# A change to a kernel

A Trainium2 kernel in raw Bass. Each change is traced through the code before it is run; then its result is given, and at the end why.

## The inputs

From the reference program:

~~~python
kernel_name = 'mk_xattn_seq_d2_seqx_r8_e36e69'
~~~

The reference program's inputs, by name, type and shape:

~~~text
x: float32 [64, 128, 128]
ctx_1024: float32 [64, 77, 128]
mask_Bx1xSxS2_fk0: float32 [64, 1, 128, 77]
L0_xattn_Wq: float32 [128, 128]
L0_xattn_bq: float32 [128]
L0_xattn_Wk: float32 [128, 128]
L0_xattn_bk: float32 [128]
L0_xattn_Wv: float32 [128, 128]
L0_xattn_bv: float32 [128]
L0_xattn_Wo: float32 [128, 128]
L0_xattn_bo: float32 [128]
L0_xattn_gamma: float32 [128]
L0_xattn_beta: float32 [128]
L1_xattn_attn_norm_w: float32 [128]
L1_xattn_to_qkv_w: float32 [128, 3072]
L1_xattn_to_out_w: float32 [1024, 128]
L1_xattn_persist_mem: float32 [16, 16, 64]
L1_xattn_mem_pool_norm_w: float32 [128]
L1_xattn_to_mem_tokens_w: float32 [128, 128]
L1_xattn_ff_norm_w: float32 [128]
L1_xattn_ff_w1: float32 [128, 682]
L1_xattn_ff_b1: float32 [682]
L1_xattn_ff_w2: float32 [341, 128]
L1_xattn_ff_b2: float32 [128]
~~~

## The kernel

This version passes the check below. Parts that the changes do not touch are left out, as marked.

~~~python
from contextlib import ExitStack
from functools import partial
import numpy as np
import concourse.bass as bass
from concourse import mybir
ALU = mybir.AluOpType
ACT = mybir.ActivationFunctionType
F32 = mybir.dt.float32
BF16 = mybir.dt.bfloat16
F32R = mybir.dt.float32r
AX_X = mybir.AxisListType.X
B, S, D = 64, 128, 128
S2 = 77
H = 16
HD0 = D // H
GROUP = 4
DH = 64
INNER = H * DH
PAIRS = H // 2
SEG = 64
NSEG = S // SEG
NPM, NM = 16, 16
PRE = 1 + NPM
VROW = HD0 + 1
KEYS = SEG + PRE
VW = DH + 1
DFF = 341
FCH = 3
FROWS = [128, 128, DFF - 256]
LN_EPS, RMS_EPS = 1e-5, 1.1920929e-07
CLAMP = 50.0
BANK = 512
NEG = -1e30
CHUNKS = 4
QK = ("q0", "k0", "q1", "k1")
def banks(ctx, nc, psum, stage, first_bank, n_banks, tasks, same_bank=()):
    names = [t[0] for t in tasks]
    steps_on = [n > 0 and name not in same_bank for n, name in enumerate(names)]
    place = [sum(steps_on[:n + 1]) % n_banks for n in range(len(names))]
    fills = [ctx.enter_context(nc.semaphore(f"{stage}_bank{first_bank + n}_filled")) for n in range(n_banks)]
    def in_bank_of(task):
        n = names.index(task)
        users = [m for m in range(len(names)) if place[m] == place[n]]
        return users, users.index(n)
    def at(task):
        return psum[:, first_bank + place[names.index(task)], :]
    def fill(task):
        return fills[place[names.index(task)]]
    def is_filled(task, seq):
        users, position = in_bank_of(task)
        return fill(task), seq * len(users) + (position + 1)
    def is_free(task, seq):
        users, position = in_bank_of(task)
        _, read, k, per_seq = tasks[users[position - 1]]
        if position > 0:
            return read, seq * per_seq + k
        return read, 0 if first(seq) else seq * per_seq + (k - per_seq)
    return at, fill, is_filled, is_free
def steps(semaphore, *names):
    return semaphore, lambda name, seq: seq * len(names) + (names.index(name) + 1)
def wait(eng, signal_count):
    signal, count = signal_count
    if not (isinstance(count, int) and count <= 0):
        eng.wait_ge(signal, count)
def passed(eng, signal):
    eng.sem_inc(signal, 1)
def first(seq):
    return isinstance(seq, int) and seq == 0
def build(nc, seq_pack, mask_t, ctx_in, cross_pack, cols_pack, rows_pack, to_qkv_w, to_out_w, persist_mem, to_mem_tokens_w, ff_w1, ff_w2,
          c_rope, c_tables, c_select, out):
    with ExitStack() as ctx:
        def sb(name, shape, dt=F32):
            return ctx.enter_context(nc.sbuf_tensor(name, shape, dt))
        def sem(name):
            return ctx.enter_context(nc.semaphore(name))
        psum = ctx.enter_context(nc.psum_tensor("psum", [128, 8, BANK], F32))
        memv_dram = nc.dram_tensor("memv_dram", (B, INNER), F32, kind="Internal").ap()
        cross_w = sb("cross_w", [128, 5 * D + GROUP])
        wq, wk, wv, wo, ident = (cross_w[:, D * n:D * (n + 1)] for n in range(5))
        wqkv = sb("wqkv", [D, 3 * INNER])
        wqkv_hi, wqkv_lo = (sb(n, [D, 3 * INNER], F32R) for n in ("wqkv_hi", "wqkv_lo"))
        wout = sb("wout", [128, PAIRS, D])
        wmem = sb("wmem", [D, D])
        w1 = sb("w1", [D, 2 * DFF])
        w2 = sb("w2", [128, FCH, D])
        cols = sb("cols", [128, 6 + 2 * FCH])
        BQ, BK, BV, NW, PW, FW = range(6)
        ff_bias = cols[:, 6:].rearrange("p (a c) -> p a c", a=2)
        half_bg = sb("half_bg", [128, FCH])
        rows = sb("rows", [128, 4, D])
        bo_rep, ga_rep, be_rep, b2_rep = (rows[:, n, :] for n in range(4))
        ident_b = sb("ident_b", [128, 128], BF16)
        rope = sb("rope", [128, 2, DH])
        headmask = cross_w[:, 5 * D:]
        causal_b = sb("causal_b", [128, SEG], BF16)
        select_b = sb("select_b", [128, H, KEYS], BF16)
        shift_b = sb("shift_b", [128, S], BF16)
        seq_in = sb("seq_in", [128, S + S2 + D])
        xT, ctxT, x_sb = seq_in[:, 0:S], seq_in[:, S:S + S2], seq_in[:, S + S2:]
        maskT = sb("maskT", [S2, S])
        wT = sb("wT", [S2, S])
        xb = sb("xb", [S, D])
        q0T = sb("q0T", [D, S])
        k0T = sb("k0T", [D, S2])
        kmask = sb("kmask", [D, GROUP, S2])
        v0 = sb("v0", [S2, H, VROW])
        z0 = sb("z0", [S2, H, S])
        rden0 = sb("rden0", [S, H])
        c0 = sb("c0", [S, D])
        c0T = sb("c0T", [D, S])
        r0 = sb("r0", [S, D])
# ... lines 112 to 142 left out
        HALF = (S2 + 1) // 2
# ... lines 144 to 163 left out
        zeros_set = sem("zeros_set")
# ... lines 165 to 167 left out
        setup_pe, setup_act, setup_dve, setup_pool = sem("setup_pe"), sem("setup_act"), sem("setup_dve"), sem("setup_pool")
        memv_stored = sem("memv_stored")
        dve_passed, pool_passed, sp_passed = sem("dve_passed"), sem("pool_passed"), sem("sp_passed")
        inputs_in = sem("inputs_in")
        wT_ready = sem("wT_ready")
        xb_ready = sem("xb_ready")
        k0_ready = sem("k0_ready")
        qkv0_ready = sem("qkv0_ready")
        kmask_ready = sem("kmask_ready")
        z_ready = sem("z_ready")
        clip_ready = sem("clip_ready")
        exp0_ready = sem("exp0_ready")
        c0_ready = sem("c0_ready")
        c0T_ready = sem("c0T_ready")
        var0_ready, rstd0_ready = sem("var0_ready"), sem("rstd0_ready")
# ... lines 183 to 211 left out
        sT_ready = sem("sT_ready")
        tanh_step = sem("tanh_step")
        silu_ready = sem("silu_ready")
        out_ready = sem("out_ready")
        out_stored = sem("out_stored")
        cross_at, cross_fill, cross_filled, cross_free = banks(ctx, nc, psum, "cross", 0, 2, [
            ("qkv", qkv0_ready, 1, 1), *[(f"score{t}", z_ready, t + 1, 4) for t in range(4)],
            ("pv", c0_ready, 1, 1), ("c0T", c0T_ready, 1, 1), ("wo", r_ready, 1, 1)])
        self_at, self_fill, self_filled, self_free = banks(ctx, nc, psum, "self", 2, 4, [
            ("xnT", xnT_lo_ready, 1, 1), ("q0", rope_ready, 1, 4), ("k0", rope_ready, 2, 4), ("v0", v_ready, 1, 2),
            ("q1", rope_ready, 3, 4), ("k1", rope_ready, 4, 4),
            *[(f"{name}T", q_ready if name[0] == "q" else k_ready, int(name[1]) + 1, 2) for name in QK],
            ("v1", v_ready, 2, 2),
# ... lines 225 to 241 left out
        CROSS_WEIGHTS_IN, WEIGHTS_IN = 16 * len(cross_loads), 16 * len(weight_loads)
        chunk = [slice(HALF * k // CHUNKS, HALF * (k + 1) // CHUNKS) for k in range(CHUNKS)]
        def columns(name):
            lo = INNER * (name[0] == "k") + BANK * int(name[1])
            return slice(lo, lo + BANK)
        block = ctx.enter_context(nc.Block())
        def pipeline(eng, body, rest_of_setup=lambda: None):
            body(0, None, None)
            rest_of_setup()
            body(1, 0, None)
            body(2, 1, 0)
            with eng.Fori(1, B - 2) as i:
                body(i + 2, i + 1, i)
            body(None, B - 1, B - 2)
            body(None, None, B - 1)
        @block.sync
        def _(sp):
            for dst, src in cross_loads:
                sp.dma_start(dst, src).then_inc(cross_w_in, 16)
            def rest_of_setup():
                sp.dma_start(wqkv[:], to_qkv_w).then_inc(wqkv_in, 16)
                for k, tokens in enumerate(chunk):
                    for half in range(2):
                        n = min(tokens.stop, S2 - HALF * half) - tokens.start
                        lo = HALF * half + tokens.start
                        sp.dma_start(ctx_all[B * half:B * (half + 1), tokens.start:tokens.start + n, :],
                                     ctx_in[:, lo:lo + n, :]).then_inc(ctx_all_in[k], 16)
                for dst, src in weight_loads:
                    sp.dma_start(dst, src).then_inc(w_in, 16)
                sp.wait_ge(zeros_set, 3)
                for s in range(NSEG):
                    sp.dma_start(vall[s][SEG + 1:KEYS, 0:H * VW].rearrange("n (h w) -> n h w", h=H)[:, :, 0:DH],
                                 persist_mem.rearrange("h n d -> n h d")).then_inc(pm_v_in, 16)
            def store(f):
                sp.wait_ge(out_ready, f + 1)
                passed(sp, sp_passed)
                sp.dma_start(out[bass.ds(f, 1), :, :].rearrange("b s d -> (b s) d"), out_sb[:]).then_inc(out_stored, 16)
            def body(c, a, f):
                if c is not None:
                    if not first(c):
                        wait(sp, cross_filled("qkv", c - 1))
                        passed(sp, sp_passed)
                    wait(sp, (xb_ready, c))
                    passed(sp, sp_passed)
                    wait(sp, (wT_ready, c))
                    passed(sp, sp_passed)
                    sp.dma_start(seq_in[:], seq_pack[bass.ds(c, 1), :, :].rearrange("b p n -> (b p) n")).then_inc(inputs_in, 16)
                    sp.dma_start(maskT[:], mask_t[bass.ds(c, 1), :, :].rearrange("b k s -> (b k) s")).then_inc(inputs_in, 16)
                if a is not None:
                    if first(a):
                        sp.wait_ge(setup_act, 4)
                        sp.dma_start(memv_dram, memv[:]).then_inc(memv_stored, 16)
                        sp.wait_ge(memv_stored, 16)
                    else:
                        wait(sp, self_filled("pv3", a - 1))
                        passed(sp, sp_passed)
                    for s in range(NSEG):
                        sp.dma_start(vall[s][SEG:SEG + 1, 0:H * VW].rearrange("n (h w) -> n h w", h=H)[:, :, 0:DH],
                                     memv_dram[bass.ds(a, 1), :].rearrange("b (h d) -> b h d", h=H)).then_inc(memv_in, 16)
                if f is not None and not first(f):
                    store(f - 1)
            pipeline(sp, body, rest_of_setup)
            store(B - 1)
            sp.wait_ge(out_stored, 16 * B)
        @block.gpsimd
        def _(pool):
            nc.gpsimd.memset(nhalf[:], -0.5).then_inc(nhalf_set, 1)
            for t in (*vall, half_gate, tanh_gate):
                nc.gpsimd.memset(t[:], 0.0).then_inc(zeros_step, 1)
            nc.gpsimd.memset(v0[:], 1.0).then_inc(zeros_set, 1)
            pool.wait_ge(zeros_step, 4)
            for s in range(NSEG):
                nc.gpsimd.memset(vall[s][:, 0:H * VW].rearrange("n (h w) -> n h w", h=H)[:, :, DH:VW], 1.0).then_inc(zeros_step, 1)
            pool.wait_ge(zeros_step, 6)
            for s in range(NSEG):
                mem_col = vall[s][SEG:SEG + 1, 0:H * VW].rearrange("n (h w) -> n h w", h=H)[:, :, DH:VW]
                nc.gpsimd.memset(mem_col, float(NM)).then_inc(zeros_set, 1)
            pool.wait_ge(setup_dve, 1)
            def body(c, a, f):
                def rotated(name):
                    pool.wait_ge(rope_ready, a * 4 + (QK.index(name) + 1))
                    sl = columns(name)
                    nc.gpsimd.tensor_tensor(ra[:, sl], ra[:, sl], rb[:, sl], ALU.add).then_inc(rot_ready, 1)
                def clamped(t):
                    lim = CLAMP * float(HD0) ** 0.5
                    zt = z0[:, 4 * t:4 * t + 4, :]
                    pool.wait_ge(z_ready, c * 4 + (t + 1))
                    passed(pool, pool_passed)
                    nc.gpsimd.tensor_scalar(zt, zt, lim, -lim, ALU.min, ALU.max).then_inc(clip_ready, 1)
                if c is not None:
                    pool.wait_ge(k0_ready, c + 1)
                    nc.gpsimd.tensor_tensor(kmask[:], headmask.unsqueeze(2).broadcast_to([D, GROUP, S2]),
                                            k0T[:].unsqueeze(1).broadcast_to([D, GROUP, S2]), ALU.mult).then_inc(kmask_ready, 1)
                if f is not None:
                    pool.wait_ge(ms1_ready, f + 1)
                    nc.gpsimd.tensor_tensor(st1[:, 2:3], st1[:, 0:1], nhalf[:], ALU.pow).then_inc(rms1_ready, 1)
                if a is not None:
                    if first(a):
                        pool.wait_ge(setup_dve, 4)
                        nc.gpsimd.tensor_tensor(pool_st[:, 1:2], pool_st[:, 0:1], nhalf[0:B, :], ALU.pow).then_inc(setup_pool, 1)
                    for name in QK:
                        rotated(name)
# ... lines 344 to 346 left out
                if a is not None:
                    if first(a):
                        pool.wait_ge(setup_act, 3)
                    else:
                        wait(pool, self_filled("score3", a - 1))
                    mk = memk[:, bass.ds(a, 1), :].rearrange("p b c -> p c b").unsqueeze(2).broadcast_to([128, PAIRS, NSEG, 1])
                    nc.gpsimd.tensor_copy(kall[:, :, :, SEG:SEG + 1], mk).then_inc(memk_ready, 1)
                if f is not None:
                    pool.wait_ge(gate_ready, f + 1)
                    wait(pool, (sT_ready, f))
                    nc.gpsimd.tensor_tensor(ug[:], tanh_gate[:], half_gate[:], ALU.mult).then_inc(tanh_step, 1)
                    pool.wait_ge(tanh_step, f + 1)
                    nc.gpsimd.tensor_tensor(ug[:], ug[:], half_gate[:], ALU.add).then_inc(silu_ready, 1)
                if c is not None:
                    pool.wait_ge(inputs_in, c * 32 + 32)
                    wait(pool, (xn_ready, c))
                    nc.gpsimd.tensor_tensor(xb[:], x_sb[:], bo_rep[:], ALU.add).then_inc(xb_ready, 1)
                    if first(c):
                        pool.wait_ge(wqkv_hi_ready, 1)
                        nc.gpsimd.tensor_tensor(wqkv_lo[:], wqkv[:], wqkv_hi[:].bitcast(F32), ALU.subtract).then_inc(wqkv_lo_ready, 1)
                if a is not None:
                    pool.wait_ge(xn_ready, a + 1)
                    wait(pool, (x1_ready, a))
                    passed(pool, pool_passed)
                    nc.gpsimd.tensor_scalar(y_keep[:], y[:], 1.0, 0.0, ALU.mult, ALU.add).then_inc(ykeep_ready, 1)
                if f is not None:
                    pool.wait_ge(x1_ready, f + 1)
                    wait(pool, (out_ready, f))
                    nc.gpsimd.tensor_tensor(x1b[:], x1[:], b2_rep[:], ALU.add).then_inc(x1b_ready, 1)
                if c is not None:
                    pool.wait_ge(var0_ready, c + 1)
                    nc.gpsimd.tensor_tensor(st0[:, 3:4], st0[:, 2:3], nhalf[:], ALU.pow).then_inc(rstd0_ready, 1)
                    pool.wait_ge(ms0_ready, c + 1)
                    nc.gpsimd.tensor_tensor(st0[:, 6:7], st0[:, 4:5], nhalf[:], ALU.pow).then_inc(rms0_ready, 1)
            pipeline(pool, body)
        @block.scalar
        def _(act):
            copy = lambda out, in_, **k: nc.scalar.activation(out, in_, ACT.Copy, **k)
            bank = lambda n: psum[:, n, :]
            act.wait_ge(nhalf_set, 1)
            nc.scalar.activation(table_in[:], nhalf[0:1, :], ACT.Exp)
            act.wait_ge(cross_w_in, CROSS_WEIGHTS_IN)
            act.wait_ge(setup_dve, 1)
            act.wait_ge(zeros_set, 3)
            def rest_of_setup():
                act.wait_ge(w_in, WEIGHTS_IN)
                for n in range(FCH):
                    nc.scalar.mul(half_bg[0:FROWS[n], n:n + 1], ff_bias[0:FROWS[n], 1, n:n + 1], 0.5)
            def memory_tokens():
                act.wait_ge(setup_pe, 3)
                copy(pool_nT[:], bank(6)[:, 0:B], scale=cols[:, PW:PW + 1]).then_inc(setup_act, 1)
                act.wait_ge(setup_pe, 4)
                copy(memT[:], bank(7)[:, 0:B]).then_inc(setup_act, 1)
                act.wait_ge(setup_pe, 5)
                copy(memk[:].rearrange("p b c -> p c b"), bank(6).rearrange("p (c b) -> p c b", c=PAIRS))
                copy(memv[:, 0:BANK], bank(7)[0:B, :], scale=float(NM)).then_inc(setup_act, 1)
                act.wait_ge(setup_pe, 6)
                copy(memv[:, BANK:2 * BANK], bank(6)[0:B, :], scale=float(NM))
                pk = bank(7)[:, 0:PAIRS * NPM].rearrange("p (c n) -> p c n", c=PAIRS)
# ... lines 406 to 408 left out
            def body(c, a, f):
                def values(t):
                    wait(act, self_filled(f"v{t}", a))
                    for s in range(NSEG):
                        dst = vall[s][0:SEG, VW * 8 * t:VW * 8 * (t + 1)].rearrange("n (h w) -> n h w", h=8)[:, :, 0:DH]
                        last = copy(dst, self_at(f"v{t}")[SEG * s:SEG * (s + 1), :].rearrange("n (h d) -> n h d", h=8))
                    last.then_inc(v_ready, 1)
                def turned(t):
                    wait(act, self_filled(f"q{t}T", a))
                    copy(qT[:, 4 * t:4 * t + 4, :].rearrange("p c i -> p (c i)"), self_at(f"q{t}T")).then_inc(q_ready, 1)
                def heads(t):
                    wait(act, ff_filled(f"oT{t}", f))
                    copy(oT[:, 4 * t:4 * t + 4, :].rearrange("p c s -> p (c s)"), ff_at(f"oT{t}")).then_inc(oT_ready, 1)
                def exp_cross(t):
                    act.wait_ge(clip_ready, c * 4 + (t + 1))
                    zt = z0[:, 4 * t:4 * t + 4, :]
                    nc.scalar.activation(zt, zt, ACT.Exp, scale=float(HD0) ** -0.5).then_inc(exp0_ready, 1)
                if a is not None:
                    wait(act, self_filled("xnT", a))
                    copy(xnT_hi[:], self_at("xnT")[:, 0:S], scale=cols[:, NW:NW + 1]).then_inc(xnT_hi_ready, 1)
                if f is not None:
                    heads(0)
                    heads(1)
                if c is not None:
                    wait(act, cross_filled("qkv", c))
                    p = cross_at("qkv")
                    wait(act, (kmask_ready, c))
                    nc.scalar.activation(k0T[:], p[:, S:S + S2], ACT.Identity, bias=cols[:, BK:BK + 1]).then_inc(k0_ready, 1)
                    nc.scalar.activation(q0T[:], p[:, 0:S], ACT.Identity, bias=cols[:, BQ:BQ + 1])
                    copy(v0[:, :, 0:HD0], p[0:S2, 256:384].rearrange("k (h d) -> k h d", h=H)).then_inc(qkv0_ready, 1)
                if f is not None:
                    wait(act, ff_filled("hnT", f))
                    copy(hnT[:], ff_at("hnT")[:, 0:S], scale=cols[:, FW:FW + 1]).then_inc(hnT_ready, 1)
                if c is not None:
                    act.wait_ge(inputs_in, c * 32 + 32)
                    wait(act, (z_ready, c * 4))
                    copy(wT[:], maskT[:], scale=0.5, bias=0.5).then_inc(wT_ready, 1)
                if c is not None and first(c):
                    act.wait_ge(wqkv_in, 16)
                    copy(wqkv_hi[:], wqkv[:]).then_inc(wqkv_hi_ready, 1)
                if a is not None:
# ... lines 450 to 452 left out
                if f is not None:
                    wait(act, ff_filled("gate", f))
                    for n in range(FCH):
                        m = FROWS[n]
# ... lines 457 to 469 left out
                if c is not None:
                    wait(act, cross_filled("c0T", c))
                    copy(c0T[:], cross_at("c0T")[:, 0:S]).then_inc(c0T_ready, 1)
                if a is not None:
                    act.wait_ge(shift_filled, a + 1)
                    copy(shift_b[0:2 * H, :], shift_at[0:2 * H, :]).then_inc(shift_ready, 1)
                    for t in range(4):
                        wait(act, self_filled(f"score{t}", a))
                        nc.scalar.activation(probs[:, 4 * t:4 * t + 4, :].rearrange("k n i -> k (n i)"),
                                             self_at(f"score{t}")[0:KEYS, :], ACT.Exp, scale=float(DH) ** -0.5).then_inc(probs_ready, 1)
            pipeline(act, body, rest_of_setup)
        @block.vector
        def _(dve):
            V = nc.vector
            def then(ins, steps_of, name, seq):
                semaphore, done = steps_of
                ins.then_inc(semaphore, 1)
                wait(dve, (semaphore, done(name, seq)))
            dve.wait_ge(cross_w_in, CROSS_WEIGHTS_IN)
            dve.wait_ge(setup_pe, 1)
            V.tensor_tensor(bo_rep[:], psum[:, 2, 256:256 + D], bo_rep[:], ALU.add).then_inc(setup_dve, 1)
            dve.wait_ge(zeros_set, 3)
            V.memset(ctx_all[B:2 * B, S2 - HALF:HALF, :], 0.0).then_inc(ctx_sums_step, 1)
            dve.wait_ge(ctx_sums_step, 1)
            def sum_tokens(k):
                dve.wait_ge(ctx_all_in[k], 32)
                V.reduce_sum(ctx_sums[:, k, :], ctx_all[:, chunk[k], :].rearrange("p s d -> p d s"), AX_X).then_inc(ctx_sums_step, 1)
            sum_tokens(0)
            sum_tokens(1)
            def rest_of_setup():
                sum_tokens(3)
                dve.wait_ge(ctx_sums_step, CHUNKS + 1)
                V.reduce_sum(ctx_sums[:, CHUNKS, :], ctx_sums[:, 0:CHUNKS, :].rearrange("p s d -> p d s"), AX_X).then_inc(setup_dve, 1)
                dve.wait_ge(w_in, WEIGHTS_IN)
            def context_means():
                dve.wait_ge(setup_pe, 2)
                V.tensor_scalar(pool_n[:, 0, :], psum[0:B, 7, 0:D], 1.0 / S2, None, ALU.mult).then_inc(setup_dve, 1)
                dve.wait_ge(setup_dve, 3)
                V.tensor_tensor_reduce(out=pool_n[:, 1, :], in0=pool_n[:, 0, :], in1=pool_n[:, 0, :], scale=1.0 / D, scalar=RMS_EPS,
                                       op0=ALU.mult, op1=ALU.add, accum_out=pool_st[:, 0:1]).then_inc(setup_dve, 1)
            def normalised_means():
                dve.wait_ge(setup_pool, 1)
                V.tensor_scalar(pool_n[:, 2, :], pool_n[:, 0, :], pool_st[:, 1:2], None, ALU.mult).then_inc(setup_dve, 1)
            def cast_tables():
                V.tensor_copy(ident_b[:], ident[:])
                V.tensor_copy(causal_b[:], stage2[:, 0:SEG])
                V.tensor_copy(shift_b[:], stage2[:, 2 * SEG:2 * SEG + S])
                V.tensor_copy(select_b[:].rearrange("p n k -> p (n k)"), stage[:]).then_inc(consts_cast, 1)
            def body(c, a, f):
                def rotary(name):
                    wait(dve, self_filled(name, a))
                    sl = columns(name)
                    p = self_at(name).rearrange("n (h d) -> n h d", h=8)
                    V.tensor_tensor(ra[:, sl].rearrange("n (h d) -> n h d", h=8), p,
                                    rope[:, 0, :].unsqueeze(1).broadcast_to([S, 8, DH]), ALU.mult)
                    p = self_at(name).rearrange("n (h e t) -> n h e t", h=8, t=2)[:, :, :, ::-1]
                    V.tensor_tensor(rb[:, sl].rearrange("n (h e t) -> n h e t", h=8, t=2), p,
                                    rope[:, 1, :].rearrange("n (e t) -> n e t", t=2).unsqueeze(1).broadcast_to([S, 8, DH // 2, 2]),
                                    ALU.mult).then_inc(rope_ready, 1)
                def masked(t):
                    wait(dve, cross_filled(f"score{t}", c))
                    V.tensor_tensor(z0[:, 4 * t:4 * t + 4, :], cross_at(f"score{t}")[0:S2, :].rearrange("k (h q) -> k h q", h=4),
                                    wT[:].unsqueeze(1).broadcast_to([S2, 4, S]), ALU.mult).then_inc(z_ready, 1)
                def context():
                    wait(dve, cross_filled("pv", c))
                    p = cross_at("pv")[:, 0:H * VROW].rearrange("n (h w) -> n h w", h=H)
                    then(V.reciprocal(rden0[:].unsqueeze(2), p[:, :, HD0:VROW]), cross_steps, "rden0", c)
                    if not first(c):
                        wait(dve, cross_filled("c0T", c - 1))
                    V.tensor_tensor(c0[:].rearrange("n (h d) -> n h d", h=H), p[:, :, 0:HD0],
                                    rden0[:].unsqueeze(2).broadcast_to([S, H, HD0]), ALU.mult).then_inc(c0_ready, 1)
                def normalised(t):
                    wait(dve, self_filled(f"pv{t}", a))
                    p = self_at(f"pv{t}")[:, 0:4 * VW].rearrange("n (h w) -> n h w", h=4)
                    then(V.reciprocal(rden1[:, 4 * t:4 * t + 4].unsqueeze(2), p[:, :, DH:VW]), self_steps, f"rden{t}", a)
                    V.tensor_tensor(o[:].rearrange("i (f n h) d -> i f h n d", f=2, h=2)[:, t // 2, t % 2, :, :], p[:, :, 0:DH],
                                    rden1[:, 4 * t:4 * t + 4].unsqueeze(2).broadcast_to([S, 4, DH]), ALU.mult).then_inc(o_ready, 1)
                if a is not None:
                    dve.wait_ge(xnT_hi_ready, a + 1)
                    V.scalar_tensor_tensor(out=xnT_lo[:], in0=self_at("xnT")[:, 0:S], scalar=cols[:, NW:NW + 1],
                                           in1=xnT_hi[:].bitcast(F32), op0=ALU.mult, op1=ALU.subtract).then_inc(xnT_lo_ready, 1)
                    rotary("q0")
                    if first(a):
                        context_means()
                if f is not None:
                    wait(dve, ff_filled("out", f))
                    dve.wait_ge(ykeep_ready, f + 1)
                    wait(dve, (x1b_ready, f))
                    V.tensor_tensor(x1[:], ff_at("out")[:, 0:D], y_keep[:], ALU.add).then_inc(x1_ready, 1)
                    dve.wait_ge(x1_ready, f + 1)
                    V.tensor_tensor_reduce(out=x1sq[:], in0=x1[:], in1=x1[:], scale=1.0 / D, scalar=RMS_EPS, op0=ALU.mult, op1=ALU.add,
# ... lines 561 to 565 left out
                if f is not None:
                    if not first(f):
                        wait(dve, ff_filled("hnT", f - 1))
                    dve.wait_ge(rms1_ready, f + 1)
                    V.tensor_scalar(hn[:], x1[:], st1[:, 2:3], None, ALU.mult).then_inc(hn_ready, 1)
                if a is not None:
                    rotary("q1")
# ... lines 573 to 642 left out
        def _(pe):
# ... lines 644 to 647 left out
            def rest_of_setup():
                pe.wait_ge(w_in, WEIGHTS_IN)
                pe.wait_ge(wqkv_lo_ready, 1)
            def context_means():
                pe.wait_ge(setup_dve, 2)
                mm(bank(7)[0:B, 0:D], stage2[:, SEG:2 * SEG], ctx_sums[:, CHUNKS, :]).then_inc(setup_pe, 1)
            def memory_tokens():
                pe.wait_ge(setup_dve, 5)
                nc.tensor.transpose(bank(6)[:, 0:B], pool_n[:, 2, :], ident[0:B, 0:B]).then_inc(setup_pe, 1)
                pe.wait_ge(setup_act, 1)
                mm(bank(7)[:, 0:B], wmem[:], pool_nT[:]).then_inc(setup_pe, 1)
                pe.wait_ge(setup_act, 2)
                for n in range(PAIRS):
                    mm(bank(6)[:, B * n:B * (n + 1)], wqkv[:, INNER + 128 * n:INNER + 128 * (n + 1)], memT[:])
                mm(bank(7)[0:B, :], memT[:], wqkv[:, 2 * INNER:2 * INNER + BANK]).then_inc(setup_pe, 1)
                pe.wait_ge(setup_act, 3)
                mm(bank(6)[0:B, :], memT[:], wqkv[:, 2 * INNER + BANK:3 * INNER])
# ... lines 665 to 669 left out
            def body(c, a, f):
                def project(name):
                    lo = INNER * "qkv".index(name[0]) + BANK * int(name[1])
                    wait(pe, self_free(name, a))
                    w = slice(lo, lo + BANK)
                    mm(self_at(name), xnT_hi[:], wqkv_hi[:, w], stop=False)
                    mm(self_at(name), xnT_hi[:], wqkv_lo[:, w], start=False, stop=False)
                    mm(self_at(name), xnT_lo[:], wqkv_hi[:, w], start=False).then_inc(self_fill(name), 1)
                def cross_scores(*groups):
                    for g in groups:
                        wait(pe, cross_free(f"score{g}", c))
                    for r in range(GROUP):
                        for g in groups:
                            rows = slice(32 * g, 32 * (g + 1))
                            last = mm(cross_at(f"score{g}")[0:S2, S * r:S * (r + 1)], kmask[rows, r, :], q0T[rows, :], start=r == 0)
                            if r == GROUP - 1:
                                last.then_inc(cross_fill(f"score{g}"), 1)
                def weigh_cross(g):
                    for h in range(GROUP * g, GROUP * (g + 1)):
                        last = mm(cross_at("pv")[:, VROW * h:VROW * (h + 1)], z0[:, h, :], v0[:, h, :])
                    return last
                def turn(name):
                    wait(pe, self_free(f"{name}T", a))
                    pe.wait_ge(rot_ready, a * 4 + (QK.index(name) + 1))
                    lo = columns(name).start
                    for n in range(4):
                        last = nc.tensor.transpose(self_at(f"{name}T")[:, 128 * n:128 * (n + 1)],
                                                   ra[:, lo + 128 * n:lo + 128 * (n + 1)], ident[:])
                    last.then_inc(self_fill(f"{name}T"), 1)
# ... lines 699 to 713 left out
                def scores(half):
                    wait(pe, self_free(f"score{2 * half + 1}", a))
                    for n in range(4):
                        for s in range(NSEG):
                            for h in range(2):
                                t, dims = 2 * half + h, slice(DH * h, DH * (h + 1))
                                mm(self_at(f"score{t}")[0:KEYS, S * n + SEG * s:S * n + SEG * (s + 1)], kall[dims, 4 * half + n, s, :],
                                   qT[dims, 4 * half + n, SEG * s:SEG * (s + 1)], start=n == 0 and s == 0, stop=False)
                def less_maxima(t):
                    for n in range(4):
                        last = mm(self_at(f"score{t}")[0:KEYS, S * n:S * (n + 1)], select_b[:, 4 * t + n, :], shift_b[:], start=False)
                    last.then_inc(self_fill(f"score{t}"), 1)
                def weigh(t):
                    for n in range(4):
                        for s in range(NSEG):
                            w = VW * head_of(t, n)
                            last = mm(self_at(f"pv{t}")[SEG * s:SEG * (s + 1), VW * n:VW * (n + 1)],
                                      probs[:, 4 * t + n, SEG * s:SEG * (s + 1)], vall[s][:, w:w + VW])
                    last.then_inc(self_fill(f"pv{t}"), 1)
                def turn_heads(t):
                    wait(pe, ff_free(f"oT{t}", f))
                    pe.wait_ge(o_ready, f * 4 + (2 * t + 2))
                    for n in range(4):
                        pair = 4 * t + n
                        last = nc.tensor.transpose(ff_at(f"oT{t}")[:, 128 * n:128 * (n + 1)],
                                                   o[:, 2 * pair:2 * pair + 2, :].rearrange("n h d -> n (h d)"), ident[:])
                    last.then_inc(ff_fill(f"oT{t}"), 1)
# ... lines 741 to 746 left out
                if c is not None:
                    wait(pe, cross_free("qkv", c))
                    pe.wait_ge(inputs_in, c * 32 + 32)
                    p = cross_at("qkv")
                    mm(p[:, 0:S], wq[:], xT[:])
                    mm(p[:, S:S + S2], wk[:], ctxT[:])
                    mm(p[0:S2, 256:256 + D], ctxT[:], wv[:]).then_inc(cross_fill("qkv"), 1)
                if f is not None:
                    turn_heads(1)
# ... lines 756 to 773 left out
                        memory_tokens()
                if f is not None:
                    wait(pe, ff_free("hnT", f))
                    pe.wait_ge(hn_ready, f + 1)
                    nc.tensor.transpose(ff_at("hnT")[:, 0:S], hn[:], ident[:]).then_inc(ff_fill("hnT"), 1)
                if c is not None:
                    pe.wait_ge(qkv0_ready, c + 1)
                    pe.wait_ge(kmask_ready, c + 1)
                    cross_scores(0, 1)
                if f is not None:
                    pe.wait_ge(hnT_ready, f + 1)
                    for name, part in (("gate", 1), ("lin", 0)):
                        wait(pe, ff_free(name, f))
                        for n in range(FCH):
# ... lines 788 to 826 left out
                if c is not None:
                    pe.wait_ge(c0T_ready, c + 1)
                    mm(cross_at("wo")[:, 0:D], c0T[:], wo[:]).then_inc(cross_fill("wo"), 1)
                if a is not None:
                    for t in range(4):
# ... lines 832 to 853 left out
def constants():
    f = np.float32
    inv = (f(1.0) / f(10000.0) ** (np.arange(0, DH, 2, dtype=f) / f(DH))).astype(f)
    ang = (np.arange(S, dtype=f)[:, None] * inv[None, :]).astype(f).astype(np.float64)
    cos, sin = np.cos(ang), np.sin(ang)
    rope = np.stack([np.repeat(cos, 2, 1), np.stack([-sin, sin], -1).reshape(S, DH)], 1).astype(f)
    head = np.arange(D)[:, None] // HD0
    headmask = (head % GROUP == np.arange(GROUP)).astype(f)
    i = np.arange(SEG)
    stack = np.tile(np.eye(SEG), (2, 1)).astype(f)
    causal = np.tile(np.where(i[None, :] > i[:, None], NEG, 0.0), (2, 1)).astype(f)
    shift = np.tile(np.concatenate([np.zeros((64, SEG)), np.where(i[:, None] > i[None, :], NEG, 0.0)]), (1, NSEG)).astype(f)
    select = np.zeros((128, H, KEYS), f)
    for part in range(2):
        for h in range(H):
            select[part * H + h, h, :] = 1.0
    for j in range(SEG):
        select[64 + j, :, j] = 1.0
    return {"ident": np.eye(128, dtype=f), "headmask": headmask, "rope": rope,
            "tables": np.concatenate([causal, stack, shift], 1), "select": select.reshape(128, -1)}
def layout(inputs):
    f = np.float32
    l0 = lambda *names: [inputs[f"L0_xattn_{n}"] for n in names]
    l1 = lambda *names: [inputs[f"L1_xattn_{n}"] for n in names]
    table = constants()
    ff_b1 = np.zeros((128, 2, FCH), f)
    for part, half in enumerate(np.split(l1("ff_b1")[0], 2)):
        for c in range(FCH):
            ff_b1[0:FROWS[c], part, c] = half[128 * c:128 * c + FROWS[c]]
    columns = l0("bq", "bk", "bv") + l1("attn_norm_w", "mem_pool_norm_w", "ff_norm_w")
    x, ctx_in = inputs["x"], inputs["ctx_1024"]
    seq_pack = np.concatenate([x.transpose(0, 2, 1), ctx_in.transpose(0, 2, 1), x], 2)
    return [seq_pack, inputs["mask_Bx1xSxS2_fk0"][:, 0].transpose(0, 2, 1), ctx_in,
            np.concatenate(l0("Wq", "Wk", "Wv", "Wo") + [table["ident"], table["headmask"]], 1),
            np.concatenate([np.stack(columns, 1), ff_b1.reshape(128, -1)], 1),
            np.stack(l0("bo", "gamma", "beta") + l1("ff_b2")),
            *l1("to_qkv_w", "to_out_w", "persist_mem", "to_mem_tokens_w", "ff_w1", "ff_w2"),
            table["rope"], table["tables"], table["select"]]
def kernel(**inputs):
    import concourse.bacc as bacc
    from concourse.bass_utils import run_bass_kernel_spmd
    nc = bacc.Bacc("TRN2", target_bir_lowering=False, num_devices=1)
    arrays, args = {}, []
    for n, value in enumerate(layout(inputs)):
        value = np.ascontiguousarray(value)
        arrays[f"in_{n}"] = value
        args.append(nc.dram_tensor(f"in_{n}", value.shape, mybir.dt.from_np(value.dtype), kind="ExternalInput").ap())
    out = nc.dram_tensor("out", (B, S, D), F32, kind="ExternalOutput").ap()
    build(nc, *args, out)
    return run_bass_kernel_spmd(nc, [arrays], core_ids=[0]).results[0]["out"]
~~~

## The check

Each version is built for the chip and then run in the instruction-level simulator with its race detector on. The run must end, and the outputs must be finite and agree with the reference within bounds. A version can fail by a data race, a semaphore race, a deadlock, NaN or inf, wrong values, a read of memory that it has not written, or a refusal by the build. The simulator fills memory that was never written with NaN and refuses most reads of bytes that still belong to an earlier tile.

## Change 1, to the kernel above

~~~diff
--- before.py
+++ after.py
@@ -75,7 +75,7 @@
             return ctx.enter_context(nc.semaphore(name))
         psum = ctx.enter_context(nc.psum_tensor("psum", [128, 8, BANK], F32))
         memv_dram = nc.dram_tensor("memv_dram", (B, INNER), F32, kind="Internal").ap()
-        cross_w = sb("cross_w", [128, 5 * D + GROUP])
+        cross_w = sb("cross_w", [128, 5 * D])
         wq, wk, wv, wo, ident = (cross_w[:, D * n:D * (n + 1)] for n in range(5))
         wqkv = sb("wqkv", [D, 3 * INNER])
         wqkv_hi, wqkv_lo = (sb(n, [D, 3 * INNER], F32R) for n in ("wqkv_hi", "wqkv_lo"))
@@ -91,7 +91,6 @@
         bo_rep, ga_rep, be_rep, b2_rep = (rows[:, n, :] for n in range(4))
         ident_b = sb("ident_b", [128, 128], BF16)
         rope = sb("rope", [128, 2, DH])
-        headmask = cross_w[:, 5 * D:]
         causal_b = sb("causal_b", [128, SEG], BF16)
         select_b = sb("select_b", [128, H, KEYS], BF16)
         shift_b = sb("shift_b", [128, S], BF16)
@@ -100,9 +99,9 @@
         maskT = sb("maskT", [S2, S])
         wT = sb("wT", [S2, S])
         xb = sb("xb", [S, D])
-        q0T = sb("q0T", [D, S])
-        k0T = sb("k0T", [D, S2])
-        kmask = sb("kmask", [D, GROUP, S2])
+        q_parts = sb("q_parts", [D, 2, S], F32R)
+        k_parts = sb("k_parts", [D, 2, S2 + 1], F32R)
+        q_heads = sb("q_heads", [D, 2, GROUP, S], F32R)
         v0 = sb("v0", [S2, H, VROW])
         z0 = sb("z0", [S2, H, S])
         rden0 = sb("rden0", [S, H])
@@ -171,9 +170,9 @@
         inputs_in = sem("inputs_in")
         wT_ready = sem("wT_ready")
         xb_ready = sem("xb_ready")
-        k0_ready = sem("k0_ready")
         qkv0_ready = sem("qkv0_ready")
-        kmask_ready = sem("kmask_ready")
+        rests_ready = sem("rests_ready")
+        q_heads_in = sem("q_heads_in")
         z_ready = sem("z_ready")
         clip_ready = sem("clip_ready")
         exp0_ready = sem("exp0_ready")
@@ -215,7 +214,7 @@
         out_ready = sem("out_ready")
         out_stored = sem("out_stored")
         cross_at, cross_fill, cross_filled, cross_free = banks(ctx, nc, psum, "cross", 0, 2, [
-            ("qkv", qkv0_ready, 1, 1), *[(f"score{t}", z_ready, t + 1, 4) for t in range(4)],
+            ("qkv", rests_ready, 1, 1), *[(f"score{t}", z_ready, t + 1, 4) for t in range(4)],
             ("pv", c0_ready, 1, 1), ("c0T", c0T_ready, 1, 1), ("wo", r_ready, 1, 1)])
         self_at, self_fill, self_filled, self_free = banks(ctx, nc, psum, "self", 2, 4, [
             ("xnT", xnT_lo_ready, 1, 1), ("q0", rope_ready, 1, 4), ("k0", rope_ready, 2, 4), ("v0", v_ready, 1, 2),
@@ -268,7 +267,7 @@
                                      ctx_in[:, lo:lo + n, :]).then_inc(ctx_all_in[k], 16)
                 for dst, src in weight_loads:
                     sp.dma_start(dst, src).then_inc(w_in, 16)
-                sp.wait_ge(zeros_set, 3)
+                sp.wait_ge(zeros_set, 4)
                 for s in range(NSEG):
                     sp.dma_start(vall[s][SEG + 1:KEYS, 0:H * VW].rearrange("n (h w) -> n h w", h=H)[:, :, 0:DH],
                                  persist_mem.rearrange("h n d -> n h d")).then_inc(pm_v_in, 16)
@@ -287,6 +286,13 @@
                     passed(sp, sp_passed)
                     sp.dma_start(seq_in[:], seq_pack[bass.ds(c, 1), :, :].rearrange("b p n -> (b p) n")).then_inc(inputs_in, 16)
                     sp.dma_start(maskT[:], mask_t[bass.ds(c, 1), :, :].rearrange("b k s -> (b k) s")).then_inc(inputs_in, 16)
+                    if not first(c):
+                        wait(sp, cross_filled("score3", c - 1))
+                        passed(sp, sp_passed)
+                    sp.wait_ge(rests_ready, c + 1)
+                    passed(sp, sp_passed)
+                    for r in range(GROUP):
+                        sp.dma_start(q_heads[r::GROUP, :, r, :].bitcast(F32), q_parts[r::GROUP, :, :].bitcast(F32)).then_inc(q_heads_in, 16)
                 if a is not None:
                     if first(a):
                         sp.wait_ge(setup_act, 4)
@@ -309,6 +315,7 @@
             for t in (*vall, half_gate, tanh_gate):
                 nc.gpsimd.memset(t[:], 0.0).then_inc(zeros_step, 1)
             nc.gpsimd.memset(v0[:], 1.0).then_inc(zeros_set, 1)
+            nc.gpsimd.memset(q_heads[:].bitcast(F32), 0.0).then_inc(zeros_set, 1)
             pool.wait_ge(zeros_step, 4)
             for s in range(NSEG):
                 nc.gpsimd.memset(vall[s][:, 0:H * VW].rearrange("n (h w) -> n h w", h=H)[:, :, DH:VW], 1.0).then_inc(zeros_step, 1)
@@ -328,10 +335,6 @@
                     pool.wait_ge(z_ready, c * 4 + (t + 1))
                     passed(pool, pool_passed)
                     nc.gpsimd.tensor_scalar(zt, zt, lim, -lim, ALU.min, ALU.max).then_inc(clip_ready, 1)
-                if c is not None:
-                    pool.wait_ge(k0_ready, c + 1)
-                    nc.gpsimd.tensor_tensor(kmask[:], headmask.unsqueeze(2).broadcast_to([D, GROUP, S2]),
-                                            k0T[:].unsqueeze(1).broadcast_to([D, GROUP, S2]), ALU.mult).then_inc(kmask_ready, 1)
                 if f is not None:
                     pool.wait_ge(ms1_ready, f + 1)
                     nc.gpsimd.tensor_tensor(st1[:, 2:3], st1[:, 0:1], nhalf[:], ALU.pow).then_inc(rms1_ready, 1)
@@ -387,7 +390,7 @@
             nc.scalar.activation(table_in[:], nhalf[0:1, :], ACT.Exp)
             act.wait_ge(cross_w_in, CROSS_WEIGHTS_IN)
             act.wait_ge(setup_dve, 1)
-            act.wait_ge(zeros_set, 3)
+            act.wait_ge(zeros_set, 4)
             def rest_of_setup():
                 act.wait_ge(w_in, WEIGHTS_IN)
                 for n in range(FCH):
@@ -432,9 +435,9 @@
                 if c is not None:
                     wait(act, cross_filled("qkv", c))
                     p = cross_at("qkv")
-                    wait(act, (kmask_ready, c))
-                    nc.scalar.activation(k0T[:], p[:, S:S + S2], ACT.Identity, bias=cols[:, BK:BK + 1]).then_inc(k0_ready, 1)
-                    nc.scalar.activation(q0T[:], p[:, 0:S], ACT.Identity, bias=cols[:, BQ:BQ + 1])
+                    wait(act, (q_heads_in, c * 64))
+                    nc.scalar.activation(k_parts[:, 0, 0:S2], p[:, S:S + S2], ACT.Identity, bias=cols[:, BK:BK + 1])
+                    nc.scalar.activation(q_parts[:, 0, :], p[:, 0:S], ACT.Identity, bias=cols[:, BQ:BQ + 1])
                     copy(v0[:, :, 0:HD0], p[0:S2, 256:384].rearrange("k (h d) -> k h d", h=H)).then_inc(qkv0_ready, 1)
                 if f is not None:
                     wait(act, ff_filled("hnT", f))
@@ -488,7 +491,7 @@
             dve.wait_ge(cross_w_in, CROSS_WEIGHTS_IN)
             dve.wait_ge(setup_pe, 1)
             V.tensor_tensor(bo_rep[:], psum[:, 2, 256:256 + D], bo_rep[:], ALU.add).then_inc(setup_dve, 1)
-            dve.wait_ge(zeros_set, 3)
+            dve.wait_ge(zeros_set, 4)
             V.memset(ctx_all[B:2 * B, S2 - HALF:HALF, :], 0.0).then_inc(ctx_sums_step, 1)
             dve.wait_ge(ctx_sums_step, 1)
             def sum_tokens(k):
@@ -551,6 +554,13 @@
                     rotary("q0")
                     if first(a):
                         context_means()
+                if c is not None:
+                    dve.wait_ge(qkv0_ready, c + 1)
+                    p = cross_at("qkv")
+                    V.scalar_tensor_tensor(out=k_parts[:, 1, 0:S2], in0=p[:, S:S + S2], scalar=cols[:, BK:BK + 1],
+                                           in1=k_parts[:, 0, 0:S2].bitcast(F32), op0=ALU.add, op1=ALU.subtract)
+                    V.scalar_tensor_tensor(out=q_parts[:, 1, :], in0=p[:, 0:S], scalar=cols[:, BQ:BQ + 1],
+                                           in1=q_parts[:, 0, :].bitcast(F32), op0=ALU.add, op1=ALU.subtract).then_inc(rests_ready, 1)
                 if f is not None:
                     wait(dve, ff_filled("out", f))
                     dve.wait_ge(ykeep_ready, f + 1)
@@ -678,11 +688,12 @@
                 def cross_scores(*groups):
                     for g in groups:
                         wait(pe, cross_free(f"score{g}", c))
-                    for r in range(GROUP):
+                    for k_part, q_part in ((0, 0), (0, 1), (1, 0)):
                         for g in groups:
                             rows = slice(32 * g, 32 * (g + 1))
-                            last = mm(cross_at(f"score{g}")[0:S2, S * r:S * (r + 1)], kmask[rows, r, :], q0T[rows, :], start=r == 0)
-                            if r == GROUP - 1:
+                            last = mm(cross_at(f"score{g}")[0:S2, :], k_parts[rows, k_part, 0:S2], q_heads[rows, q_part, :, :].rearrange("p r i -> p (r i)"),
+                                      start=(k_part, q_part) == (0, 0), stop=k_part == 1)
+                            if k_part == 1:
                                 last.then_inc(cross_fill(f"score{g}"), 1)
                 def weigh_cross(g):
                     for h in range(GROUP * g, GROUP * (g + 1)):
@@ -777,8 +788,8 @@
                     pe.wait_ge(hn_ready, f + 1)
                     nc.tensor.transpose(ff_at("hnT")[:, 0:S], hn[:], ident[:]).then_inc(ff_fill("hnT"), 1)
                 if c is not None:
-                    pe.wait_ge(qkv0_ready, c + 1)
-                    pe.wait_ge(kmask_ready, c + 1)
+                    pe.wait_ge(rests_ready, c + 1)
+                    pe.wait_ge(q_heads_in, c * 64 + 64)
                     cross_scores(0, 1)
                 if f is not None:
                     pe.wait_ge(hnT_ready, f + 1)
@@ -857,8 +868,6 @@
     ang = (np.arange(S, dtype=f)[:, None] * inv[None, :]).astype(f).astype(np.float64)
     cos, sin = np.cos(ang), np.sin(ang)
     rope = np.stack([np.repeat(cos, 2, 1), np.stack([-sin, sin], -1).reshape(S, DH)], 1).astype(f)
-    head = np.arange(D)[:, None] // HD0
-    headmask = (head % GROUP == np.arange(GROUP)).astype(f)
     i = np.arange(SEG)
     stack = np.tile(np.eye(SEG), (2, 1)).astype(f)
     causal = np.tile(np.where(i[None, :] > i[:, None], NEG, 0.0), (2, 1)).astype(f)
@@ -869,7 +878,7 @@
             select[part * H + h, h, :] = 1.0
     for j in range(SEG):
         select[64 + j, :, j] = 1.0
-    return {"ident": np.eye(128, dtype=f), "headmask": headmask, "rope": rope,
+    return {"ident": np.eye(128, dtype=f), "rope": rope,
             "tables": np.concatenate([causal, stack, shift], 1), "select": select.reshape(128, -1)}
 def layout(inputs):
     f = np.float32
@@ -880,11 +889,13 @@
     for part, half in enumerate(np.split(l1("ff_b1")[0], 2)):
         for c in range(FCH):
             ff_b1[0:FROWS[c], part, c] = half[128 * c:128 * c + FROWS[c]]
-    columns = l0("bq", "bk", "bv") + l1("attn_norm_w", "mem_pool_norm_w", "ff_norm_w")
+    interleaved = lambda w: w.reshape(-1, D // 32, GROUP, HD0).swapaxes(2, 3).reshape(w.shape)
+    bq, bk, bv = l0("bq", "bk", "bv")
+    columns = [interleaved(bq), interleaved(bk), bv] + l1("attn_norm_w", "mem_pool_norm_w", "ff_norm_w")
     x, ctx_in = inputs["x"], inputs["ctx_1024"]
     seq_pack = np.concatenate([x.transpose(0, 2, 1), ctx_in.transpose(0, 2, 1), x], 2)
     return [seq_pack, inputs["mask_Bx1xSxS2_fk0"][:, 0].transpose(0, 2, 1), ctx_in,
-            np.concatenate(l0("Wq", "Wk", "Wv", "Wo") + [table["ident"], table["headmask"]], 1),
+            np.concatenate([interleaved(w) for w in l0("Wq", "Wk")] + l0("Wv", "Wo") + [table["ident"]], 1),
             np.concatenate([np.stack(columns, 1), ff_b1.reshape(128, -1)], 1),
             np.stack(l0("bo", "gamma", "beta") + l1("ff_b2")),
             *l1("to_qkv_w", "to_out_w", "persist_mem", "to_mem_tokens_w", "ff_w1", "ff_w2"),
~~~

### Trace

1. The diff, hunk by hunk.
 - `cross_w` shrinks from 644 to 640 columns, and `headmask` goes.
 - `q0T`, `k0T` and `kmask` are replaced by F32R tiles `q_parts` [128,2,128], `k_parts` [128,2,78] and `q_heads` [128,2,4,128].
 - Semaphores `k0_ready` and `kmask_ready` go; `rests_ready` and `q_heads_in` come.
 - The reader entry of the "qkv" task in cross banks 0-1 becomes `rests_ready`.
 - SP: the `zeros_set` wait goes from 3 to 4. In `body(c)` there are new waits on score3 of c-1 and `rests_ready`, then four DMAs into `q_heads`.
 - Pool: a memset of `q_heads` is added and the kmask product removed.
 - ACT: `zeros_set` 4, writes to `k_parts` and `q_parts` part 0, and a wait on `q_heads_in` at c*64.
 - DVE: `zeros_set` 4 and two `scalar_tensor_tensor` for part 1.
 - PE: `cross_scores` becomes three products per group, with new waits.
 - Host: the columns of Wq, Wk, bq and bk are interleaved; the headmask table is dropped.

2. `cross_w` and the host. The host array has 4*128 + 128 = 640 columns, equal to `5 * D`. The only printed reader of `headmask` was the removed Pool product. The definition of `cross_loads` is left out, so its slices are not seen. Space: `q0T`, `k0T` and `kmask` held 512 + 308 + 1232 = 2052 bytes per partition; the new tiles hold 1024 + 624 + 4096 = 5744. Growth is about 3.7 KB, and the total cannot be formed from the printed lines.

3. Does the head permutation match the strided DMAs? `reshape(-1, 4, GROUP, 8).swapaxes(2, 3)` sends head 4g+r, dim d to position 32g + 4d + r. `q_parts[r::GROUP]` picks partitions r, r+4, ..., 32 of them, which is head r of each group. They land in `q_heads[..., r, :]`, and the other rows of block r stay zero from the memset. K is permuted identically, so contracting 32 rows of group g gives head 4g+r at columns 128r to 128r+127. That is the old score layout, which `masked` reads as `(h q)`. The step over partitions is in dim 0, as a DMA requires.

4. `zeros_set` counts: v0 gives 1, `q_heads` gives 1, the two `mem_col` memsets give 2. The total is 4, and all three waiters ask for 4. Pool reaches them with waits only on its own `zeros_step` 4 and 6. The memset therefore finishes before ACT writes part 0, hence before `rests_ready`, hence before any `q_heads` DMA. This closes.

5. Legality of the new DVE operands. `in0=p[:, S:S + S2]` is in PSUM and `in1` is in SBUF. The Trainium skill's PSUM page permits one PSUM tensor input to VectorE and does not count pointer scalars, so `cols[:, BK:BK+1]` is harmless. Outputs are 4 bytes wide in SBUF. In `cross_scores`, the moving operand is 4*128 = 512 columns, one bank. The stationary is 32 rows by 77 columns at starts 0, 32, 64, 96. `mm` is left out, and the F32R handling of tiles written through `bitcast(F32)` by memset and DMA depends on builder behaviour that is not printed; a small doubt about a refusal remains.

6. Accumulation in `cross_scores`. For each g the order is (0,0) with start, (0,1), then (1,0) with stop. Groups 0 and 1 sit in different banks: the place list is qkv 0, score0 1, score1 0, score2 1, score3 0. The start therefore clears only its own bank's bits. Each group increments its fill once, at `k_part == 1`. score1 reuses qkv's bank and waits through `cross_free` on `rests_ready`, c+1. The DVE is the last reader of qkv and waited on `qkv0_ready`, so ACT and DVE do not read that bank together.

7. Reuse in a middle trip, c = 5. ACT overwrites `q_parts` after `q_heads_in` >= 320, when the DMAs of sequences 0 to 4 have finished (5*64). Each sequence adds 4*16 = 64. PE waits for 384. `k_parts` is rewritten only after qkv of 5 is filled. PE computes that after the scores of 4, and matmuls complete in program order. The next `q_heads` DMAs wait for score3 of c-1. Values and reuse are sound here.

8. The removed Pool block took `pool.wait_ge(k0_ready, c + 1)` with it; the printed Pool neighbours wait on `ms1_ready`, `setup_dve` and `rope_ready` for themselves, so nothing visible leaned on it.

9. Now the first SP trip. `pipeline` runs `body(0, None, None)` and only then `rest_of_setup()`. In body(0), `xb_ready` 0 and `wT_ready` 0 are skipped by `wait`, the two input DMAs are issued, and the score3 wait is skipped because c is first. Then comes `sp.wait_ge(rests_ready, c + 1)`, a real wait for 1. Before the change nothing in SP's body(0) blocked. Who supplies the 1?

10. `rests_ready` is incremented only by the DVE, in its `body`. Before its pipeline, the DVE runs at function level `sum_tokens(0)` and `sum_tokens(1)`. Each begins `dve.wait_ge(ctx_all_in[k], 32)`. The DVE's waits precede its body(0) in the program, so its new block is not reached until `ctx_all_in[0]` and `ctx_all_in[1]` are 32.

11. Who raises `ctx_all_in[0]`? The printed increments are `.then_inc(ctx_all_in[k], 16)` for two halves, which give exactly 32. They sit in SP's `rest_of_setup`, after SP's body(0). Could another queue issue them? The printed starts of the ACT, Pool and DVE blocks issue no such DMA. The target of 32 equals the two SP copies alone.

12. The cycle: SP waits at `rests_ready` >= 1 in body(0). The DVE waits at `ctx_all_in[0]` >= 32 before body(0). The DMA that would raise it lies behind SP's wait. The earlier DVE waits (`cross_w_in`, `setup_pe` 1, `zeros_set` 4, and `ctx_sums_step` 1 for its own memset) do not break it. `rests_ready` stays 0 for any timing. PE can fill qkv for 0 and ACT can write part 0, and then both wait too: PE on `rests_ready` 1, and ACT on `wqkv_in` 16 at the latest, whose DMA is also in SP's `rest_of_setup`.

13. Is the steady loop otherwise live? At c = 1, a = 0, the DVE's new block follows `xnT_lo` and `rotary("q0")` of a, which need PE and `wqkv_lo_ready`, not the memv DMAs that SP holds back. No second cycle shows in the printed part; `body` is partly left out. The start is never passed in any case.

14. Weighing. The layout, counts and PSUM use hold. The SP wait placed ahead of `rest_of_setup` closes a cycle with `sum_tokens(0)` that is certain on every schedule. A refusal over the F32R operands could come earlier, and no printed line shows one. The forecast is a deadlock in the first trip, with SP stopped on `rests_ready` and the DVE on `ctx_all_in[0]`.

Verdict before the run: it deadlocks (chance of passing: 3 in 100).

### Result

The version deadlocked.

~~~text
DeadlockException: Deadlock detected!
simulate(): machine quiescent with 19 timeline(s) still parked — deadlock:
  core 0 I-1235: parked on SemWait { wait: SyncWait { sync_type: semaphore, id: 127, ant_name: Some("rests_ready"), wait_mode: sem_ge_imm, wait_value: Some(1), wait_reg: None }, receive_overhead_ns: 12 }
  core 0 I-222: parked on SemWait { wait: SyncWait { sync_type: semaphore, id: 129, ant_name: Some("z_ready"), wait_mode: sem_ge_imm, wait_value: Some(1), wait_reg: None }, receive_overhead_ns: 8 }
  core 0 I-454: parked on SemWait { wait: SyncWait { sync_type: semaphore, id: 107, ant_name: Some("wqkv_in"), wait_mode: sem_ge_imm, wait_value: Some(16), wait_reg: None }, receive_overhead_ns: 8 }
  core 0 I-60: parked on SemWait { wait: SyncWait { sync_type: semaphore, id: 127, ant_name: Some("rests_ready"), wait_mode: sem_ge_imm, wait_value: Some(1), wait_reg: None }, receive_overhead_ns: 0 }
[cut]
~~~

## Trying a fix

Steps 9 to 12 found this cycle. The printed waits on `rests_ready` 1 and `wqkv_in` 16 fit it; the cut list hides `ctx_all_in`. A repair can let SP issue its setup DMAs before waiting for sequence 0, so here its spread moves to the end of `rest_of_setup`.

~~~diff
--- before.py
+++ after.py
@@ -272,4 +272,10 @@
                     sp.dma_start(vall[s][SEG + 1:KEYS, 0:H * VW].rearrange("n (h w) -> n h w", h=H)[:, :, 0:DH],
                                  persist_mem.rearrange("h n d -> n h d")).then_inc(pm_v_in, 16)
+                spread_queries(0)
+            def spread_queries(c):
+                sp.wait_ge(rests_ready, c + 1)
+                passed(sp, sp_passed)
+                for r in range(GROUP):
+                    sp.dma_start(q_heads[r::GROUP, :, r, :].bitcast(F32), q_parts[r::GROUP, :, :].bitcast(F32)).then_inc(q_heads_in, 16)
             def store(f):
                 sp.wait_ge(out_ready, f + 1)
@@ -290,8 +296,5 @@
                         wait(sp, cross_filled("score3", c - 1))
                         passed(sp, sp_passed)
-                    sp.wait_ge(rests_ready, c + 1)
-                    passed(sp, sp_passed)
-                    for r in range(GROUP):
-                        sp.dma_start(q_heads[r::GROUP, :, r, :].bitcast(F32), q_parts[r::GROUP, :, :].bitcast(F32)).then_inc(q_heads_in, 16)
+                        spread_queries(c)
                 if a is not None:
                     if first(a):
~~~

SP now issues the `ctx_all`, `wqkv` and weight DMAs before it waits for `rests_ready` 1, so `sum_tokens(0)` and `sum_tokens(1)` can finish and the DVE can supply that count. Each sequence still adds 64 to `q_heads_in`, and later sequences keep their wait on score3. No space is added. The remaining risk is a race or a wrong value that the early stop hid, or a second cycle through left-out lines; the printed order shows none. Chance of passing: 82 in 100.

The patched version passed the check.

The pass bears out that the cycle ran through SP's setup loads, which stood behind its wait for sequence 0, and no second fault showed; the patched version was not run on a chip. The patch cures the fault. It keeps all of the change and gives up only the place of sequence 0's spread, which now follows all the other DMAs of SP's `rest_of_setup` and the wait for `zeros_set` 4. Moving `sum_tokens(0)` and `sum_tokens(1)` behind the DVE's `rests_ready` increment would, by the printed lines, also break the cycle; no run tested that.

## Why change 1 failed

The rule comes from the code: each queue meets its waits in program order, so a DMA that stands behind a wait cannot help to raise the count which that wait needs. In the first kernel SP's `body(0)` had no blocking wait, so the loads always went out.

A chip would hang too; the Trainium skill's page on debugging hangs lists unsatisfiable semaphore waits as a cause.

The trace in hindsight. The forecast was right. Steps 9 to 12 decided it, and they hold. The recounts hold: 2052 and 5744 bytes, 4 for `zeros_set`, 64 per sequence. Step 5's doubt about F32R operands is settled for the build and the simulator, since this version ran and the patched version passed; a chip was not run. The pass also settles step 2's space total and the unseen `cross_loads`, and bears out step 13's view that the steady loop is live. Steps 2, 5 and 13 rested partly on left-out lines; step 11 inferred from the count of 32 that no other queue loads `ctx_all`.

To carry over. When a change adds a wait to a queue, trace the signalling engine back from its increment and check that none of its earlier waits needs, directly or through another queue, anything that stands behind the new wait. Setup DMAs issued after the first loop body are easy to miss.
